# A change to a kernel

A Trainium2 kernel in raw Bass. Each change is traced through the code before it is run; then its result is given, and at the end why.

## The inputs

From the reference program:

~~~python
kernel_name = 'mk_vit_tower_d2_tok_img1024_r4_d17c4e'
~~~

The reference program's inputs, by name, type and shape:

~~~text
x: float32 [16, 3, 96, 96]
L0_tok_W: float32 [256, 768]
L0_tok_b: float32 [256]
L0_tok_cls_token: float32 [1, 1, 256]
L0_tok_pos_embed: float32 [1, 37, 256]
L0_attn_W_kv: float32 [256, 64]
L0_attn_g_kv: float32 [64]
L0_attn_W_kdec: float32 [64, 256]
L0_attn_W_vdec: float32 [64, 256]
L0_attn_W_q: float32 [256, 128]
L0_attn_W_qdec: float32 [128, 256]
L0_attn_W_krope: float32 [256, 512]
L0_attn_W_qrope: float32 [128, 512]
L0_attn_W_o: float32 [256, 256]
L0_ffn_shared_up: float32 [1, 256, 1024]
L0_ffn_shared_down: float32 [1, 1024, 256]
L0_ffn_routed_up: float32 [8, 256, 1024]
L0_ffn_routed_down: float32 [8, 1024, 256]
L0_ffn_router_w: float32 [256, 8]
L1_attn_w_in: float32 [256, 256]
L1_attn_w_x: float32 [256, 96]
L1_attn_w_dt: float32 [64, 256]
L1_attn_b_dt: float32 [256]
L1_attn_A_log: float32 [256, 16]
L1_attn_Dp: float32 [256]
L1_ffn_gate_weight: float32 [64, 256]
L1_ffn_e_bias: float32 [64]
L1_ffn_w1: float32 [64, 128, 256]
L1_ffn_w2: float32 [64, 256, 128]
L1_ffn_w3: float32 [64, 128, 256]
L1_ffn_shared_gate: float32 [256, 256]
L1_ffn_shared_up: float32 [256, 256]
L1_ffn_shared_down: float32 [256, 256]
~~~

## The kernel

This version passes the check below. Parts that the changes do not touch are left out, as marked.

~~~python
from contextlib import ExitStack
import numpy as np
import concourse.bass as bass
from concourse import mybir
F32 = mybir.dt.float32
BF16 = mybir.dt.bfloat16
ALU = mybir.AluOpType
ACT = mybir.ActivationFunctionType
AX = mybir.AxisListType
P = 128
B = 16
T = 37
NT = B * T
NTILE = -(-NT // P)
ROWS = [min(P, NT - P * t) for t in range(NTILE)]
NPAD = NTILE * P
HALF = NT // 2
D = 256
KP = 768 // P
LN_EPS = 1e-5
RMS_EPS = 1e-6
NH, HD, RD = 16, 16, 32
R_KV, R_Q = 64, 128
SCALE = float(HD + RD) ** -0.5
IMGS = 3
GR = IMGS * T
GROUPS = [(g * GR, min(GR, NT - g * GR)) for g in range(-(-NT // GR))]
NG = len(GROUPS)
MASKED = -1e30
SCR_ROPE = 16 * NT + NG * NH * 32 + 4 * NT + 2 * NT + 4 * P
# ... lines 31 to 34 left out
SHARED = SLOTS0
TS = 2 * P
ITEMS0 = (K0 * NT + (E0 - 1) * (TS - 1)) // TS
CHUNKS = -(-NT // TS)
NS = 16
R_DT = 64
DT_MIN, DT_MAX = 0.001, 0.1
E1, F1 = 66, 128
NR1, NGRP, TOPG, TOPK = 64, 8, 4, 8
CAP = 256
SCALE1 = 2.5
SLOTS1 = 3
NI = 72
W1C = 2 * 2 * F1 + D
REMOVED = -3e38
def vit_tower(nc, A, out):
    ctx = ExitStack()
    with ctx:
        def sb(name, shape, dt=F32):
            return ctx.enter_context(nc.sbuf_tensor(name, shape, dt))
        def sem(name):
            return ctx.enter_context(nc.semaphore(name))
        PS = ctx.enter_context(nc.psum_tensor("PS", [P, 8, 512], F32))
# ... lines 58 to 64 left out
        ident = sb("ident", [P, P])
        identb = sb("identb", [P, P], BF16)
        onesb = sb("onesb", [P, P], BF16)
        upperb = sb("upperb", [P, P], BF16)
        maskb = sb("maskb", [GR, 4, GR], BF16)
        ones64 = sb("ones64", [R_KV, R_KV])
        before = sb("before", [P, 8, 8])
# ... lines 72 to 88 left out
        SCR = 22800
        scratch = sb("scratch", [P, SCR])
        def views(*shapes):
            at, out_ = 0, []
            for rows, shape in shapes:
                n = int(np.prod(shape))
                v = scratch[0:rows, at:at + n]
                if len(shape) > 1:
                    names = "abcd"[:len(shape)]
                    v = v.rearrange(f"p ({' '.join(names)}) -> p {' '.join(names)}",
                                    **{c: s for c, s in zip(names[1:], shape[1:])})
                out_.append(v)
                at += n
            assert at <= SCR, at
            return out_
        w0up = sb("w0up", [P, SLOTS0 + 1, 2, F0])
        w0dn = sb("w0dn", [P, SLOTS0 + 1, FT0, D])
        w0flat = w0up[:, :, :, :].rearrange("p s c f -> p (s c f)")
        patches = w0flat[:, 0:KP * NT].rearrange("p (k n) -> p k n", k=KP)
        wtok = w0dn[:, 0, 0:KP, :]
        rowsel = w0dn[0:T + 2, 1, 0:3, :].rearrange("p a b -> p (a b)")[:, 0:NT]
        posb = w0dn[0:T + 2, 2, 0, :]
        (qk, vpad, OT, kvn, qc, wkac, rt) = views(
            (P, (2, 4, 2, NT)), (GR, (NG, NH, 32)), (P, (4, NT)), (R_KV, (NT,)), (P, (NT,)), (R_KV, (4, P)),
            (P, (2, 4, NT)))
        rope_at = SCR_ROPE
        prob = scratch[0:GR, rope_at:rope_at + 3 * 8 * GR].rearrange("p (b h n) -> p b h n", b=3, h=8)
        probT = scratch[0:GR, rope_at + 3 * 8 * GR:rope_at + 5 * 8 * GR].rearrange("p (b h n) -> p b h n", b=2, h=8)
        kv_sb, sq, rms, rrms = (w0flat[0:R_KV, 3072 + k * NT:3072 + (k + 1) * NT] for k in range(4))
        wkar = w0flat[:, 0:1024].rearrange("p (c m n) -> p c m n", c=2, m=4)
        wkbr = w0flat[:, 1024:2048].rearrange("p (c m n) -> p c m n", c=2, m=4)
        wqa = w0flat[:, 2048:2560].rearrange("p (m n) -> p m n", m=4)
        wqb = w0flat[:, 2560:3072].rearrange("p (m n) -> p m n", m=4)
        mx = sb("mx", [GR, NH])
        rsum = sb("rsum", [GR, NH])
        (hT0, xe, xeT, ysb, yg) = views((P, (FT0, NT)), (P, (SLOTS0, 2 * D)), (P, (2, 2, TS)), (P, (2, 2 * D)),
                                        (P, (K0, NTILE, D)))
        by_expert = nc.dram_tensor("by_expert", (ITEMS0 + SLOTS0, 2, P, D), F32, kind="Internal").ap()
        zeros = sb("zeros", [P, D])
        chosen0b = sb("chosen0b", [P, NTILE, 8], BF16)
        nitems = sb("nitems", [P, 8])
        upto_items = sb("upto_items", [P, 8])
        first_slot = sb("first_slot", [P, 8])
        ones8 = sb("ones8", [P, 8])
        slot_of = sb("slot_of", [P, NTILE, 8])
        slots8 = sb("slots8", [P, NTILE, 8])
        slots = sb("slots", [P, K0, NTILE], mybir.dt.uint32)
        gate_k = sb("gate_k", [P, K0, NTILE])
        item_cmp = sb("item_cmp", [1, ITEMS0 + SLOTS0, 8])
        place2 = sb("place2", [1, ITEMS0 // SLOTS0])
        item_e = sb("item_e", [1, ITEMS0 + SLOTS0])
        items = sb("items", [1, ITEMS0 + SLOTS0 + 1], mybir.dt.int32)
        lg0 = sb("lg0", [P, NTILE, 8])
        p0 = sb("p0", [P, NTILE, 8])
        r5 = sb("r5", [P, NTILE])
# ... lines 144 to 146 left out
        BA = 4
# ... lines 148 to 180 left out
        attn_in = sem("attn_in")
        attn2_in = sem("attn2_in")
        route_in = sem("route_in")
        scan_in = sem("scan_in")
        embed_mm = sem("embed_mm")
        dve_step = sem("dve_step")
        act_step = sem("act_step")
        var_ready = sem("var_ready")
        std_ready = sem("std_ready")
        xn_ready = sem("xn_ready")
        xT_mm = sem("xT_mm")
        xT_lo = sem("xT_lo")
        xT_hi = sem("xT_hi")
        kv_mm, kv_ready, sq_ready, ms_mm, rms_ready, kvn_ready = (
            sem(n) for n in ("kv_mm", "kv_ready", "sq_ready", "ms_mm", "rms_ready", "kvn_ready"))
        qc_mm, qc_ready = sem("qc_mm"), sem("qc_ready")
        rope_mm, rope_read, rope_done = sem("rope_mm"), sem("rope_read"), sem("rope_done")
        v_mm, v_ready, v_ones = sem("v_mm"), sem("v_ready"), sem("v_ones")
        s_mm, s_shift, p_ready = sem("s_mm"), sem("s_shift"), sem("p_ready")
        exp_ready, sums_ready = sem("exp_ready"), sem("sums_ready")
        pt_mm, pt_ready = sem("pt_mm"), sem("pt_ready")
        pv_mm, o_ready, wo_mm = sem("pv_mm"), sem("o_ready"), sem("wo_mm")
        h_attn = sem("h_attn")
        r0_mm, r0_shift, r0_exp = sem("r0_mm"), sem("r0_shift"), sem("r0_exp")
        up_in = [sem(f"up_in{s}") for s in range(SLOTS0 + 1)]
        dn_in = [sem(f"dn_in{s}") for s in range(SLOTS0 + 1)]
        zeros_ready, chosen0_ready, pos0_mm = (
            sem(n) for n in ("zeros_ready", "chosen0_ready", "pos0_mm"))
        items_ready, slots_ready, sorted_out = sem("items_ready"), sem("slots_ready"), sem("sorted_out")
        xe_in = [sem(f"xe_in{s}") for s in range(SLOTS0)]
        y_out = [sem(f"y_out{s}") for s in range(SLOTS0)]
        yg_in = [sem(f"yg_in{t}") for t in range(NTILE)]
        y_all_out = sem("y_all_out")
        xeT_mm, xeT_ready = sem("xeT_mm"), sem("xeT_ready")
        up_mm, gelu_done, y_mm, y_taken = sem("up_mm"), sem("gelu_done"), sem("y_mm"), sem("y_taken")
        u_mm, u_ready, dtl_mm, dtl_ready = sem("u_mm"), sem("u_ready"), sem("dtl_mm"), sem("dtl_ready")
        b_mm, b_ready, c_mm, c_ready = sem("b_mm"), sem("b_ready"), sem("c_mm"), sem("c_ready")
        dt_mm, sp_abs, sp_ln, sp_max = sem("dt_mm"), sem("sp_abs"), sem("sp_ln"), sem("sp_max")
        dt_ready, dtu_ready, a_exp, a_ready = sem("dt_ready"), sem("dtu_ready"), sem("a_exp"), sem("a_ready")
        c3_ready, inp3_ready = sem("c3_ready"), sem("inp3_ready")
        g_mm, inp_ready, ring_ready, du_ready = sem("g_mm"), sem("inp_ready"), sem("ring_ready"), sem("du_ready")
        barA_ready, ib_mm, cb_mm, scanned = sem("barA_ready"), sem("ib_mm"), sem("cb_mm"), sem("scanned")
        hc_ready, hc_used, yscan_mm = sem("hc_ready"), sem("hc_used"), sem("yscan_mm")
        r1_mm, sig_ready, chosen_ready, pos_mm = sem("r1_mm"), sem("sig_ready"), sem("chosen_ready"), sem("pos_mm")
        w1_in = [sem(f"w1_in{s}") for s in range(SLOTS1)]
        count_mm, active_ready, place_mm, onehot_ready, lists_mm, lists_ready = (
            sem(n) for n in ("count_mm", "active_ready", "place_mm", "onehot_ready", "lists_mm", "lists_ready"))
        gu_mm, silu_ready, hT_ready = sem("gu_mm"), sem("silu_ready"), sem("hT_ready")
        y1_mm, y1_taken, out_done = sem("y1_mm"), sem("y1_taken"), sem("out_done")
        block = ctx.enter_context(nc.Block())
        YG = [(0, 1), (2, 3), (4,)]
        @block.sync
        def _(sp):
            for k in range(KP):
                sp.dma_start(patches[:, k, :], A["patchesT"][k]).then_inc(patch_in[k], 16)
                sp.dma_start(wtok[:, k, :], A["W_tok"][k]).then_inc(patch_in[k], 16)
            sp.dma_start(rowsel, A["rowsel"]).then_inc(pos_in, 16)
            sp.dma_start(posb, A["posb"]).then_inc(pos_in, 16)
            sp.dma_start(ident[:, :], A["ident"]).then_inc(ident_in, 16)
            for dst, name in ((wkv[:, :, :], "wkv"), (wq[:, :, :], "wq"), (g_kv[:, :], "g_kv"),
                              (ones64[:, :], "ones64"), (wkac, "wkac"), (cosT[:, :], "cosT"),
                              (sinT[:, :], "sinT"), (wvdec[:, :], "wvdec"), (wo[:, :, :], "wo"),
                              (maskb[:, :, :], "maskb"), (identb[:, :], "identb")):
                sp.dma_start(dst, A[name]).then_inc(attn_in, 16)
            sp.wait_ge(embed_mm, NTILE)
            for dst, name in ((wqa, "wqa"), (wqb, "wqb"), (wkar, "wkar"), (wkbr, "wkbr")):
                sp.dma_start(dst, A[name]).then_inc(attn2_in, 16)
            for dst, name in ((rw0[:, :, :], "rw0"), (gw1[:, :, :], "gw1"), (e_bias[:, :], "e_bias"),
                              (before[:, :, :], "before"), (onesb[:, :], "onesb"), (upperb[:, :], "upperb"),
                              (validb[:, :], "validb"), (upto[:, :], "upto"), (place[:, :], "place"),
                              (numbers[:, :], "numbers")):
                sp.dma_start(dst, A[name]).then_inc(route_in, 16)
            for dst, name in ((w_in[:, :, :], "w_in"), (w_x[:, :, :], "w_x"), (w_dt[:, :], "w_dt"),
                              (b_dt[:, :], "b_dt"), (a_log[:, :, :], "a_log"), (d_p[:, :], "d_p"),
                              (sel[:, :, :], "sel")):
                sp.dma_start(dst, A[name]).then_inc(scan_in, 16)
            sp.dma_start(w0dn[:, SHARED], A["w0dn"][0]).then_inc(dn_in[SHARED], 16)
            sp.wait_ge(rope_mm, 8)
            sp.dma_start(w0up[:, SHARED], A["w0up"][0]).then_inc(up_in[SHARED], 16)
            for s in range(2):
                sp.dma_start(w1s[:, s, :], A["w1"][NR1 + s]).then_inc(w1_in[s], 16)
            sp.wait_ge(items_ready, 1)
            iters0 = sp.value_load(items[0:1, ITEMS0 + SLOTS0:ITEMS0 + SLOTS0 + 1], min_val=2, max_val=ITEMS0 // SLOTS0)
            for s in range(SLOTS0):
                e = sp.value_load(items[0:1, s:s + 1], min_val=1, max_val=E0 - 1)
                sp.dma_start(w0up[:, s], A["w0up"][e]).then_inc(up_in[s], 16)
                sp.dma_start(w0dn[:, s], A["w0dn"][e]).then_inc(dn_in[s], 16)
            with sp.Fori(0, iters0 - 1) as i:
                for s in range(SLOTS0):
                    e = sp.value_load(items[0:1, bass.ds(i * SLOTS0 + (SLOTS0 + s), 1)], min_val=1, max_val=E0 - 1)
                    sp.wait_ge(up_mm, i * (SLOTS0 * 4) + (FT0 + (s + 1) * 4))
                    sp.dma_start(w0up[:, s], A["w0up"][e]).then_inc(up_in[s], 16)
                    sp.wait_ge(y_mm, i * SLOTS0 + (3 + s + 1))
                    sp.dma_start(w0dn[:, s], A["w0dn"][e]).then_inc(dn_in[s], 16)
            sp.wait_ge(lists_ready, 1)
            iters = sp.value_load(lists[0:1, 2 * NI:2 * NI + 1], min_val=2, max_val=-(-NR1 // SLOTS1))
            for s in range(SLOTS1):
                if s < 2:
                    sp.wait_ge(y1_mm, 3 * (s + 1))
                e = sp.value_load(lists[0:1, s:s + 1], min_val=0, max_val=NR1 - 1)
                sp.dma_start(w1s[:, s, :], A["w1"][e]).then_inc(w1_in[s], 16)
            with sp.Fori(0, iters - 1) as i:
                for s in range(SLOTS1):
                    e = sp.value_load(lists[0:1, bass.ds(i * SLOTS1 + (SLOTS1 + s), 1)], min_val=0, max_val=NR1 - 1)
                    sp.wait_ge(y1_mm, i * (SLOTS1 * 3) + (6 + (s + 1) * 3))
                    sp.dma_start(w1s[:, s, :], A["w1"][e]).then_inc(w1_in[s], 16)
            for t in range(NTILE):
                sp.wait_ge(y1_taken, iters * (3 * SLOTS1) + (6 + t // 2 + 1))
                sp.dma_start(out[t * P:t * P + ROWS[t], :], h[0:ROWS[t], t, :]).then_inc(out_done, 16)
            sp.wait_ge(out_done, 16 * NTILE)
        @block.gpsimd
        def _(pool):
            nc.gpsimd.memset(vpad[:, :, :, HD:32], 0.0).then_inc(v_ones, 1)
            nc.gpsimd.memset(zeros[:, :], 0.0).then_inc(zeros_ready, 1)
            for idx in range(8):
                which, m = idx // 4, idx % 4
                pool.wait_ge(rope_read, idx + 1)
                r = rt[:, idx % 2]
                nc.gpsimd.tensor_tensor(qk[:, which, m, 0, :], r[:, 0, :], r[:, 1, :], ALU.subtract)
                nc.gpsimd.tensor_tensor(qk[:, which, m, 1, :], r[:, 2, :], r[:, 3, :], ALU.add).then_inc(rope_done, 1)
            pool.wait_ge(zeros_ready, 1)
            rows_by_expert = by_expert.rearrange("i j p d -> (i j p) d")
            part = (ITEMS0 + SLOTS0) * TS // SLOTS0
            for s in range(SLOTS0):
                pool.dma_start(rows_by_expert[s * part:(s + 1) * part].rearrange("(p r) d -> p r d", p=P),
                               zeros[:, :].unsqueeze(1).broadcast_to([P, part // P, D])).then_inc(y_out[s], 16)
            for u in range(2 * NG):
                rows = GROUPS[u // 2][1]
                x = u % 2
                pool.wait_ge(sums_ready, u + 1)
                nc.gpsimd.tensor_tensor(prob[0:rows, u % 3, :, 0:rows], prob[0:rows, u % 3, :, 0:rows],
                                        rsum[0:rows, 8 * x:8 * x + 8].unsqueeze(2).broadcast_to([rows, 8, rows]),
                                        ALU.mult).then_inc(p_ready, 1)
            pool.wait_ge(items_ready, 1)
            iters0 = pool.value_load(items[0:1, ITEMS0 + SLOTS0:ITEMS0 + SLOTS0 + 1], min_val=2, max_val=ITEMS0 // SLOTS0)
            for s in range(SLOTS0):
                pool.wait_ge(y_out[s], 16)
            pool.wait_ge(slots_ready, 1)
            for t in range(NTILE):
                for k in range(K0):
                    nc.gpsimd.indirect_dma_start(
                        rows_by_expert, bass.IndirectOffsetOnAxis(ap=slots[0:ROWS[t], k, t:t + 1], axis=0),
                        xn[0:ROWS[t], t, :], None).then_inc(sorted_out, 16)
            pool.wait_ge(sorted_out, 16 * NTILE * K0)
            for s in range(SLOTS0):
                pool.dma_start(xe[:, s, :].rearrange("p (j d) -> p j d", j=2),
                               by_expert[s].rearrange("j p d -> p j d")).then_inc(xe_in[s], 16)
            with pool.Fori(0, iters0) as i:
                for s in range(SLOTS0):
                    pool.wait_ge(xeT_mm, i * SLOTS0 + (s + 1))
                    pool.dma_start(xe[:, s, :].rearrange("p (j d) -> p j d", j=2),
                                   by_expert[i * SLOTS0 + (SLOTS0 + s)].rearrange("j p d -> p j d")).then_inc(xe_in[s], 16)
                    pool.wait_ge(y_taken, i * SLOTS0 + (6 + s + 1))
                    pool.dma_start(by_expert[i * SLOTS0 + s].rearrange("j p d -> p j d"),
                                   ysb[:, s, :].rearrange("p (j d) -> p j d", j=2)).then_inc(y_out[s], 16)
            for s in range(SLOTS0):
                pool.wait_ge(xe_in[s], iters0 * 16 + 16)
            for s in range(SLOTS0):
                pool.wait_ge(y_out[s], iters0 * 16 + 16)
            pool.sem_inc(y_all_out, 1)
            pool.wait_ge(y_all_out, 1)
            for t in range(NTILE):
                for k in range(K0):
                    nc.gpsimd.indirect_dma_start(
                        yg[0:ROWS[t], k, t, :], None, rows_by_expert,
                        bass.IndirectOffsetOnAxis(ap=slots[0:ROWS[t], k, t:t + 1], axis=0)).then_inc(yg_in[t], 16)
        @block.scalar
        def _(act):
            steps = [0]
            def link(ins):
                steps[0] += 1
                ins.then_inc(act_step, 1)
                act.wait_ge(act_step, steps[0])
            def layernorm(l):
                act.wait_ge(var_ready, l + 1)
                nc.scalar.activation(std[:, :], mv[:, :, 1], ACT.Sqrt, bias=LN_EPS).then_inc(std_ready, 1)
                act.wait_ge(xT_mm, l + 1)
                nc.scalar.copy(xT[:, 1, :], PS[:, 2:4, :].rearrange("p b n -> p (b n)")[:, 0:NPAD]).then_inc(xT_hi, 1)
            layernorm(0)
            act.wait_ge(qc_mm, 1)
            nc.scalar.copy(qc.rearrange("p (b n) -> p b n", b=2), PS[:, 2:4, 0:HALF]).then_inc(qc_ready, 1)
            act.wait_ge(kv_ready, 1)
            nc.scalar.activation(sq, kv_sb, ACT.Square).then_inc(sq_ready, 1)
            act.wait_ge(ms_mm, 1)
            nc.scalar.activation(rms.rearrange("p (b n) -> p b n", b=2), PS[0:R_KV, 4:6, 0:HALF], ACT.Sqrt,
                                 bias=RMS_EPS).then_inc(rms_ready, 1)
            act.wait_ge(v_ones, 1)
            for i in range(NG // 2):
                act.wait_ge(v_mm, i + 1)
                rows = GR if i < NG // 2 - 1 else None
                if rows:
                    nc.scalar.copy(vpad[:, 2 * i:2 * i + 2, :, 0:HD],
                                   PS[0:GR, 4 + i, :].rearrange("p (g h d) -> p g h d", g=2, h=NH)).then_inc(v_ready, 1)
                else:
                    last = GROUPS[-1][1]
                    nc.scalar.copy(vpad[:, 2 * i, :, 0:HD],
                                   PS[0:GR, 4 + i, 0:D].rearrange("p (h d) -> p h d", h=NH))
                    nc.scalar.copy(vpad[0:last, 2 * i + 1, :, 0:HD],
                                   PS[0:last, 4 + i, D:2 * D].rearrange("p (h d) -> p h d", h=NH)).then_inc(v_ready, 1)
            def exps(u):
                rows = GROUPS[u // 2][1]
                p = prob[0:rows, u % 3, :, 0:rows]
                act.wait_ge(s_shift, u + 1)
                nc.scalar.activation(p, p, ACT.Exp, scale=SCALE).then_inc(exp_ready, 1)
            exps(0)
            exps(1)
            exps(2)
            for kind, unit in SCHEDULE:
                g, x = divmod(unit, 2)
                c0, rows = GROUPS[g]
                if kind == "P":
                    if unit >= 2:
                        act.wait_ge(pv_mm, unit - 1)
                    for q in range(2):
                        k = 2 * unit + q
                        act.wait_ge(pt_mm, k + 1)
                        nc.scalar.copy(probT[0:rows, x, 4 * q:4 * q + 4, 0:rows],
                                       PS[0:rows, 4 + k % 3, 0:4 * GR].rearrange("p (c n) -> p c n", c=4)[:, :, 0:rows]).then_inc(pt_ready, 1)
                elif kind == "S":
                    exps(unit)
                elif kind == "V" and x:
                    act.wait_ge(pv_mm, unit + 1)
                    nc.scalar.copy(OT[:, :, c0:c0 + rows],
                                   PS[:, 7, 0:4 * GR].rearrange("p (m n) -> p m n", m=4)[:, :, 0:rows]).then_inc(o_ready, 1)
            layernorm(1)
            act.wait_ge(r0_shift, 1)
            nc.scalar.activation(lg0[:, :, :], lg0[:, :, :], ACT.Exp).then_inc(r0_exp, 1)
            for f in range(FT0):
                z = f % 2
                act.wait_ge(up_mm, f + 1)
                nc.scalar.activation(hT0[:, f, :].rearrange("p (b n) -> p b n", b=2),
# ... lines 412 to 424 left out
            for c in range(2):
                last = nc.scalar.copy(u[:, c, :].rearrange("p (b n) -> p b n", b=2), PS[:, 2 * c:2 * c + 2, 0:HALF])
            last.then_inc(u_ready, 1)
            act.wait_ge(dtl_mm, 1)
            nc.scalar.copy(dtl.rearrange("p (b n) -> p b n", b=2), PS[0:R_DT, 4:6, 0:HALF]).then_inc(dtl_ready, 1)
            act.wait_ge(b_mm, 1)
            nc.scalar.copy(bT.rearrange("p (b n) -> p b n", b=2), PS[0:NS, 6:8, 0:HALF]).then_inc(b_ready, 1)
            act.wait_ge(c_mm, 1)
            nc.scalar.copy(cT.rearrange("p (b n) -> p b n", b=2), PS[0:NS, 4:6, 0:HALF]).then_inc(c_ready, 1)
            act.wait_ge(sp_max, 1)
            link(nc.scalar.activation(spa, spb, ACT.Abs))
# ... lines 436 to 452 left out
            def silu_of(x):
                for n in range(2):
                    act.wait_ge(gu_mm, x * 2 + (n + 1))
                    nc.scalar.activation(silu_g[:, n, :], PS[:, 2 * n, 0:HALF], ACT.Silu).then_inc(silu_ready, 1)
# ... lines 457 to 464 left out
        def _(dve):
            steps = [0]
            def step(ins):
                steps[0] += 1
                ins.then_inc(dve_step, 1)
            def settle():
                dve.wait_ge(dve_step, steps[0])
            def link(ins):
                step(ins)
                settle()
# ... lines 475 to 488 left out
            def rank_of(score):
                sj = score.unsqueeze(2).broadcast_to([P, NTILE, 8, 8])
                se = score.unsqueeze(3).broadcast_to([P, NTILE, 8, 8])
                step(nc.vector.tensor_tensor(cmp_gt[:, :, :, :], sj, se, ALU.is_gt))
                link(nc.vector.tensor_tensor(cmp_eq[:, :, :, :], sj, se, ALU.is_equal))
                link(nc.vector.tensor_tensor(cmp_eq[:, :, :, :].rearrange("p t e j -> p t (e j)"),
                                             cmp_eq[:, :, :, :].rearrange("p t e j -> p t (e j)"),
                                             before[:, :, :].rearrange("p e j -> p (e j)").unsqueeze(1).broadcast_to([P, NTILE, 64]),
                                             ALU.mult))
                link(nc.vector.tensor_tensor(cmp_gt[:, :, :, :], cmp_gt[:, :, :, :], cmp_eq[:, :, :, :], ALU.add))
                link(nc.vector.tensor_reduce(rank[:, :, :], cmp_gt[:, :, :, :], AX.X, ALU.add))
# ... lines 500 to 503 left out
            for t in range(NTILE):
                dve.wait_ge(embed_mm, t + 1)
                step(nc.vector.tensor_copy(h[0:ROWS[t], t, :], PS[0:ROWS[t], t, 0:D]))
            settle()
# ... lines 508 to 514 left out
            dve.wait_ge(attn_in, 11 * 16)
            nc.vector.scalar_tensor_tensor(kvn, kv_sb, g_kv[:, 0:1], rrms, ALU.mult, ALU.mult).then_inc(kvn_ready, 1)
            def table(tab):
                return tab[:, :].unsqueeze(1).broadcast_to([P, 8, T])
            for idx in range(8):
                b0 = 4 * (idx % 2)
                dve.wait_ge(rope_mm, idx + 1)
                if idx >= 2:
                    dve.wait_ge(rope_done, idx - 1)
                for j, (src, tab) in enumerate(((0, cosT), (2, sinT), (2, cosT), (0, sinT))):
                    for n in range(2):
# ... lines 526 to 529 left out
            def shift_scores(u):
                g, x = divmod(u, 2)
                rows = GROUPS[g][1]
                m8 = mx[0:rows, 8 * x:8 * x + 8].rearrange("p (j m) -> p j m", j=2)
                S = PS[0:rows, 2 * x:2 * x + 2, 0:4 * GR].rearrange("p j (m n) -> p j m n", m=4)[:, :, :, 0:rows]
                dve.wait_ge(s_mm, u + 1)
                link(nc.vector.tensor_reduce(m8, S, AX.X, ALU.max))
                if u >= 3:
                    dve.wait_ge(pt_mm, 2 * (u - 3) + 2)
                nc.vector.tensor_tensor(prob[0:rows, u % 3, :, 0:rows].rearrange("p (j m) n -> p j m n", j=2), S,
                                        m8.unsqueeze(3).broadcast_to([rows, 2, 4, rows]), ALU.subtract).then_inc(s_shift, 1)
            def sums(u):
                rows = GROUPS[u // 2][1]
                rs = rsum[0:rows, 8 * (u % 2):8 * (u % 2) + 8]
                dve.wait_ge(exp_ready, u + 1)
                if u >= 2:
                    dve.wait_ge(p_ready, u - 1)
                link(nc.vector.tensor_reduce(rs, prob[0:rows, u % 3, :, 0:rows], AX.X, ALU.add))
                nc.vector.reciprocal(rs, rs).then_inc(sums_ready, 1)
            shift_scores(0)
            for unit in range(1, 2 * NG):
                shift_scores(unit)
                sums(unit - 1)
            sums(2 * NG - 1)
            for t in range(NTILE):
                dve.wait_ge(wo_mm, t + 1)
# ... lines 556 to 560 left out
            def over_e(v, n=8):
                return v[:, :].unsqueeze(2).broadcast_to([P, NTILE, n])
            link(nc.vector.tensor_reduce(r5[:, :], logits, AX.X, ALU.max))
            nc.vector.tensor_tensor(lg0[:, :, :], logits, over_e(r5), ALU.subtract).then_inc(r0_shift, 1)
# ... lines 565 to 637 left out
            def split3(parts, x):
                link(nc.vector.tensor_copy(parts[0:NS, :], x))
                link(nc.vector.tensor_tensor(rest[:, 0, :], x, parts[0:NS, :], ALU.subtract))
                link(nc.vector.tensor_copy(parts[32:32 + NS, :], rest[:, 0, :]))
                link(nc.vector.tensor_copy(mid_b[:, :], rest[:, 0, :]))
                link(nc.vector.tensor_tensor(rest[:, 1, :], rest[:, 0, :], mid_b[:, :], ALU.subtract))
                return nc.vector.tensor_copy(parts[64:64 + NS, :], rest[:, 1, :])
            dve.wait_ge(c_ready, 1)
            split3(c3, cT).then_inc(c3_ready, 1)
# ... lines 647 to 669 left out
            IB = PS[:, 3:5, :].rearrange("p b n -> p (b n)")[:, 0:NT]
            CB = PS[:, 5:7, :].rearrange("p b n -> p (b n)")[:, 0:NT]
# ... lines 672 to 692 left out
            def hidden(x):
                for n in range(2):
                    dve.wait_ge(silu_ready, x * 2 + (n + 1))
                    nc.vector.tensor_tensor(hT1[:, n * HALF:(n + 1) * HALF], silu_g[:, n, :], PS[:, 2 * n + 1, 0:HALF],
                                            ALU.mult).then_inc(hT_ready, 1)
            def add_output(x, gate):
                for grp, tiles in enumerate(YG):
                    dve.wait_ge(y1_mm, x * 3 + (grp + 1))
                    dve.wait_ge(y1_taken, x * 3 + (grp + 1))
                    for t in tiles:
                        y = PS[0:ROWS[t], 4 + grp, (t % 2) * D:(t % 2 + 1) * D]
                        if gate is None:
                            last = nc.vector.tensor_tensor(h[0:ROWS[t], t, :], y, h[0:ROWS[t], t, :], ALU.add)
                        else:
                            last = nc.vector.scalar_tensor_tensor(h[0:ROWS[t], t, :], y, gate(t), h[0:ROWS[t], t, :],
                                                                  ALU.mult, ALU.add)
                    last.then_inc(y1_taken, 1)
# ... lines 710 to 769 left out
        def _(pe):
            mm = nc.tensor.matmul
            def transpose_xn(l):
                if l == 0:
                    pe.wait_ge(ident_in, 16)
                for t in range(NTILE):
                    pe.wait_ge(xn_ready, NTILE * l + t + 1)
                    for c in range(2):
                        last = nc.tensor.transpose(PS[:, 2 * c + t // 4, (t % 4) * P:(t % 4 + 1) * P],
                                                   xn[:, t, c * P:(c + 1) * P], ident[:, :])
                last.then_inc(xT_mm, 1)
                pe.wait_ge(xT_lo, l + 1)
                pe.wait_ge(xT_hi, l + 1)
            def half(n):
                return slice(n * HALF, (n + 1) * HALF)
            for k in range(KP):
                pe.wait_ge(patch_in[k], 32)
                for t in range(NTILE):
                    mm(PS[0:ROWS[t], t, 0:D], patches[:, k, t * P:t * P + ROWS[t]], wtok[:, k, :], start=(k == 0), stop=False)
            pe.wait_ge(pos_in, 32)
            for t in range(NTILE):
                mm(PS[0:ROWS[t], t, 0:D], rowsel[:, t * P:t * P + ROWS[t]], posb, start=False, stop=True).then_inc(embed_mm, 1)
            transpose_xn(0)
            pe.wait_ge(attn_in, 11 * 16)
# ... lines 794 to 802 left out
            for n in range(2):
                last = mm(PS[0:R_KV, 4 + n, 0:HALF], ones64[:, :], sq[:, half(n)], start=True, stop=True)
            last.then_inc(ms_mm, 1)
            pe.wait_ge(qc_ready, 1)
            pe.wait_ge(attn2_in, 4 * 16)
            for idx in range(8):
# ... lines 809 to 812 left out
                    pe.wait_ge(rope_read, idx - 1)
                if idx == 4:
                    pe.wait_ge(kvn_ready, 1)
                for n in range(2):
                    if which == 0:
                        mm(PS[:, b0 + n, 0:HALF], wqa[:, m, :], qc[:, half(n)], start=True, stop=True)
                        last = mm(PS[:, b0 + 2 + n, 0:HALF], wqb[:, m, :], qc[:, half(n)], start=True, stop=True)
                    else:
                        mm(PS[:, b0 + n, 0:HALF], wkac[:, m, :], kvn[:, half(n)], start=True, stop=False)
                        for c in range(2):
                            mm(PS[:, b0 + n, 0:HALF], wkar[:, c, m, :], xT[:, c, half(n)], start=False, stop=c == 1)
                        for c in range(2):
                            last = mm(PS[:, b0 + 2 + n, 0:HALF], wkbr[:, c, m, :], xT[:, c, half(n)], start=c == 0, stop=c == 1)
                last.then_inc(rope_mm, 1)
            pe.wait_ge(rope_read, 8)
            for g, (c0, rows) in enumerate(GROUPS):
                last = mm(PS[0:rows, 4 + g // 2, (g % 2) * D:(g % 2 + 1) * D], kvn[:, c0:c0 + rows], wvdec[:, :],
                          start=True, stop=True)
                if g % 2:
                    last.then_inc(v_mm, 1)
            pe.wait_ge(rope_done, 8)
            def scores_of(u):
                g, x = divmod(u, 2)
                c0, rows = GROUPS[g]
                if u >= 2:
                    pe.wait_ge(s_shift, u - 1)
                for j in (2 * x, 2 * x + 1):
                    S = PS[0:rows, j, 0:4 * GR].rearrange("p (m n) -> p m n", m=4)
                    for m in range(4):
                        for ab in range(2):
                            mm(S[:, m, 0:rows], qk[32 * j:32 * j + 32, 0, m, ab, c0:c0 + rows],
                               qk[32 * j:32 * j + 32, 1, m, ab, c0:c0 + rows], start=(m == 0 and ab == 0), stop=False,
                               skip_group_check=True)
                    last = mm(S[:, :, 0:rows], identb[0:rows, 0:rows], maskb[0:rows, :, 0:rows], start=False, stop=True,
                              skip_group_check=True)
                last.then_inc(s_mm, 1)
            def transpose_p(u):
                rows = GROUPS[u // 2][1]
                pe.wait_ge(p_ready, u + 1)
                for q in range(2):
                    k = 2 * u + q
                    if k >= 3:
                        pe.wait_ge(pt_ready, k - 2)
                    for y in range(4):
                        last = nc.tensor.transpose(PS[0:rows, 4 + k % 3, y * GR:y * GR + rows], prob[0:rows, u % 3, 4 * q + y, 0:rows],
                                                   ident[0:rows, 0:rows])
                    last.then_inc(pt_mm, 1)
            def times_v(u):
                g, x = divmod(u, 2)
                rows = GROUPS[g][1]
                if x == 0 and g:
                    pe.wait_ge(o_ready, g)
                pe.wait_ge(pt_ready, 2 * u + 2)
                for y in range(8):
                    j, m = 2 * x + y // 4, y % 4
                    last = mm(PS[32 * j:32 * j + 32, 7, m * GR:m * GR + rows], vpad[0:rows, g, 4 * m + j, :],
                              probT[0:rows, x, y, 0:rows], start=True, stop=True)
                last.then_inc(pv_mm, 1)
            scores_of(0)
            scores_of(1)
            scores_of(2)
            pe.wait_ge(v_ready, 3)
            for kind, unit in SCHEDULE:
                {"P": transpose_p, "S": scores_of, "V": times_v}[kind](unit)
            pe.wait_ge(o_ready, NG)
            for t in range(NTILE):
                for m in range(4):
                    last = mm(PS[0:ROWS[t], t, 0:D], OT[:, m, t * P:t * P + ROWS[t]], wo[:, m, :], start=m == 0, stop=m == 3)
                last.then_inc(wo_mm, 1)
            transpose_xn(1)
            pe.wait_ge(route_in, 10 * 16)
            for t in range(NTILE):
                for c in range(2):
                    last = mm(PS[:, 7, 8 * t:8 * t + 8], xT[:, c, t * P:(t + 1) * P], rw0[:, c, :], start=c == 0, stop=c == 1)
            last.then_inc(r0_mm, 1)
            pe.wait_ge(up_in[SHARED], 16)
            for f in range(FT0):
                z = f % 2
                if f >= 2:
                    pe.wait_ge(gelu_done, f - 1)
                for n in range(2):
                    for c in range(2):
# ... lines 895 to 897 left out
                if f == FT0 // 2:
                    pe.wait_ge(chosen0_ready, 1)
                    for t in range(NTILE):
                        for e in range(t):
                            mm(PS[:, 7, 64 + 8 * t:72 + 8 * t], onesb[:, :], chosen0b[:, e, :], start=e == 0, stop=False)
                        mm(PS[:, 7, 64 + 8 * t:72 + 8 * t], upperb[:, :], chosen0b[:, t, :], start=t == 0, stop=True)
                    for t in range(NTILE):
                        last = mm(PS[:, 7, 112:120], onesb[:, :], chosen0b[:, t, :], start=t == 0, stop=t == NTILE - 1)
                    last.then_inc(pos0_mm, 1)
            pe.wait_ge(dn_in[SHARED], 16)
            for grp, tiles in enumerate(YG):
                pe.wait_ge(y_taken, grp + 1)
                for t in tiles:
                    for f in range(FT0):
                        if t == 0:
                            pe.wait_ge(gelu_done, f + 1)
                        last = mm(PS[0:ROWS[t], 4 + grp, (t % 2) * D:(t % 2 + 1) * D],
                                  hT0[:, f, t * P:t * P + ROWS[t]], w0dn[:, SHARED, f, :], start=f == 0, stop=f == FT0 - 1)
                last.then_inc(y_mm, 1)
            def transpose_item(s):
                for j in range(2):
                    for c in range(2):
                        last = nc.tensor.transpose(PS[:, 7, c * TS + j * P:c * TS + (j + 1) * P],
                                                   xe[:, s, j * D + c * P:j * D + (c + 1) * P], ident[:, :])
                last.then_inc(xeT_mm, 1)
# ... lines 923 to 926 left out
            with pe.Fori(0, iters0) as i:
                for s in range(SLOTS0):
# ... lines 929 to 940 left out
                    for j in range(2):
                        for f in range(FT0):
                            if j == 0 and f % 2 == 0:
                                pe.wait_ge(gelu_done, i * (SLOTS0 * 4) + (FT0 + s * 4 + f // 2 + 1))
                            last = mm(PS[:, 4 + s, j * D:(j + 1) * D], hT0[:, f, s * TS + j * P:s * TS + (j + 1) * P],
                                      w0dn[:, s, f, :], start=f == 0, stop=f == FT0 - 1)
                    last.then_inc(y_mm, 1)
            transpose_xn(2)
# ... lines 949 to 955 left out
            def project(bank, rows, w, done):
                for n in range(2):
                    for k in range(2):
                        last = mm(PS[0:rows, bank + n, 0:HALF], w_x[:, k, w:w + rows], u[:, k, half(n)], start=k == 0, stop=k == 1)
                last.then_inc(done, 1)
# ... lines 961 to 963 left out
            for c in range(2):
                for n in range(2):
                    last = mm(PS[:, 2 * c + n, 0:HALF], w_dt[:, c * P:(c + 1) * P], dtl[:, half(n)], start=True, stop=True)
            last.then_inc(dt_mm, 1)
            project(4, NS, R_DT + NS, c_mm)
# ... lines 969 to 975 left out
            for bank in range(3):
                mm(PS[:, bank, :], zerosb[:, 0:P], zerosb[:, :], start=True, stop=False, skip_group_check=True)
            pe.wait_ge(du_ready, 1)
            def add_to_y(src, c):
                for t in range(NTILE):
                    last = mm(PS[0:ROWS[t], t // 2, (t % 2) * D + c * P:(t % 2) * D + (c + 1) * P],
                              src[:, t * P:t * P + ROWS[t]], ident[:, :], start=False, stop=False, skip_group_check=True)
                return last
            def broadcast(bank, row, n, done):
                mm(PS[:, bank, 0:512], sel[:, n, :], row[:, 0:512], start=True, stop=True)
                mm(PS[:, bank + 1, 0:NT - 512], sel[:, n, :], row[:, 512:NT], start=True, stop=True).then_inc(done, 1)
            for c in range(2):
                add_to_y(du[:, c, :], c)
# ... lines 989 to 1003 left out
            for bank in range(3):
                last = mm(PS[:, bank, :], zerosb[:, 0:P], zerosb[:, :], start=False, stop=True, skip_group_check=True)
            last.then_inc(yscan_mm, 1)
            transpose_xn(3)
# ... lines 1008 to 1011 left out
            def expert_up(s, x):
                for n in range(2):
                    for j in range(2):
                        for c in range(2):
                            w = (2 * j + c) * F1
                            last = mm(PS[:, 2 * n + j, 0:HALF], w1s[:, s, w:w + F1], xT[:, c, half(n)], start=c == 0, stop=c == 1)
                    last.then_inc(gu_mm, 1)
            def expert_down(s, x):
                for grp, tiles in enumerate(YG):
                    pe.wait_ge(hT_ready, x * 2 + (1 if grp == 0 else 2))
                    pe.wait_ge(y1_taken, x * 3 + (grp + 1))
                    for t in tiles:
                        last = mm(PS[0:ROWS[t], 4 + grp, (t % 2) * D:(t % 2 + 1) * D],
                                  hT1[:, t * P:t * P + ROWS[t]], w1s[:, s, 4 * F1:4 * F1 + D], start=True, stop=True)
                    last.then_inc(y1_mm, 1)
            for x in range(2):
# ... lines 1028 to 1036 left out
            for t in range(NTILE):
                for s in range(t):
                    mm(PS[:, 7, NR1 * t:NR1 * (t + 1)], onesb[:, :], chosenb[:, s, :], start=s == 0, stop=False)
                last = mm(PS[:, 7, NR1 * t:NR1 * (t + 1)], upperb[:, :], chosenb[:, t, :], start=t == 0, stop=True)
            last.then_inc(pos_mm, 1)
            pe.wait_ge(active_ready, 1)
            mm(PS[0:NR1, 6, 256:257], upto[:, :], activeb[:, :], start=True, stop=True).then_inc(place_mm, 1)
            pe.wait_ge(onehot_ready, 1)
            for k in range(2):
                mm(PS[0:1, 6, 256 + k * NI:256 + (k + 1) * NI], numbers[:, k:k + 1], onehot[:, :], start=True, stop=True)
            mm(PS[0:1, 7, 384:384 + NI], numbers[:, 2:3], onehot[:, :], start=True, stop=True).then_inc(lists_mm, 1)
            pe.wait_ge(lists_ready, 1)
            iters = pe.value_load(lists[0:1, 2 * NI:2 * NI + 1], min_val=2, max_val=-(-NR1 // SLOTS1))
# ... lines 1050 to 1054 left out
SCHEDULE = []
for _u in range(2 * NG):
    SCHEDULE.append(("P", _u))
    if _u + 3 < 2 * NG:
        SCHEDULE.append(("S", _u + 3))
    SCHEDULE.append(("V", _u))
def shape_constants():
# ... lines 1062 to 1067 left out
    rowsel[T + 1, n] = n % T != 0
    r = np.arange(GR)
    ok = (r[:, None] // T == r[None, :] // T) & (r[None, :] <= r[:, None])
    inv = (1.0 / 10000.0 ** (np.arange(0, RD, 2, dtype=np.float32) / RD)).astype(f)
# ... lines 1072 to 1079 left out
    before = np.broadcast_to(np.tril(np.ones((8, 8), f), -1), (P, 8, 8))
    valid = (np.arange(NPAD) < NT).astype(f).reshape(NTILE, P).T
    e = np.arange(NR1, dtype=f)
    return dict(validb=valid.astype(bf), upto=np.triu(np.ones((NR1, NR1), f)).astype(bf),
                place=np.ascontiguousarray(np.broadcast_to(np.arange(1, NI + 1, dtype=f), (NR1, NI))),
                numbers=np.stack([e, e + 1, np.ones(NR1, f)], 1),
                rowsel=rowsel, ident=np.eye(P, dtype=f), identb=np.eye(P, dtype=f).astype(bf),
                onesb=np.ones((P, P), bf), upperb=np.triu(np.ones((P, P), f), 1).astype(bf),
                maskb=np.ascontiguousarray(np.broadcast_to(np.where(ok, 0.0, MASKED).astype(f)[:, None, :], (GR, 4, GR))).astype(bf),
                ones64=np.full((R_KV, R_KV), 1.0 / R_KV, f), cosT=cosT, sinT=sinT, sel=sel,
                before=np.ascontiguousarray(before))
def rows_first(w, k=P):
    return w.reshape(w.shape[0] // k, k, w.shape[1]).transpose(1, 0, 2)
def head_quads(w, width, parts):
    o = np.zeros((w.shape[0], 4, 4, 32), w.dtype)
    w4 = w.reshape(w.shape[0], 4, 4, width)
    for (a, b), at in parts:
        o[:, :, :, at:at + b - a] = w4[:, :, :, a:b]
    return o.reshape(w.shape[0], 4, 128)
def kernel(**inputs):
    import concourse.bacc as bacc
    from concourse.bass_utils import run_bass_kernel_spmd
    I = {k: np.asarray(v) for k, v in inputs.items()}
# ... lines 1103 to 1128 left out
    a["w0up"] = up.reshape(E0, 2, P, F0).transpose(0, 2, 1, 3)
    a["w0dn"] = dn.reshape(E0, FT0, P, D).transpose(0, 2, 1, 3)
    a["w_in"] = rows_first(I["L1_attn_w_in"])
    a["w_x"] = rows_first(I["L1_attn_w_x"])
# ... lines 1133 to 1142 left out
    def gated(w):
        return w.transpose(0, 2, 1).reshape(E1, 2, P, F1).transpose(0, 2, 1, 3).reshape(E1, P, 2 * F1)
    a["w1"] = np.concatenate([gated(w1), gated(w3), w2.transpose(0, 2, 1)], 2)
    a.update(shape_constants())
    nc = bacc.Bacc("TRN2", target_bir_lowering=False, num_devices=1)
    arrays, aps = {}, {}
    for name, v in a.items():
        v = np.ascontiguousarray(v)
        arrays[f"in_{name}"] = v
        aps[name] = nc.dram_tensor(f"in_{name}", v.shape, mybir.dt.from_np(v.dtype), kind="ExternalInput").ap()
    out = nc.dram_tensor("out_0", (NT, D), F32, kind="ExternalOutput").ap()
    vit_tower(nc, aps, out)
    r = run_bass_kernel_spmd(nc, [arrays], core_ids=[0])
    return np.asarray(r.results[0]["out_0"]).reshape(B, T, D)
~~~

## The check

Each version is built for the chip and then run in the instruction-level simulator with its race detector on. The run must end, and the outputs must be finite and agree with the reference within bounds. A version can fail by a data race, a semaphore race, a deadlock, NaN or inf, wrong values, a read of memory that it has not written, or a refusal by the build. The simulator fills memory that was never written with NaN and refuses most reads of bytes that still belong to an earlier tile. The race detector takes semaphore waits and drains, with what follows from them, as order. Queue order serves between TensorE's matmuls and transposes, except in the row-tile case below; on another engine it does not order a compute instruction's write after an earlier compute instruction's read, whatever the distance. It also counts as data races, when nothing orders them, two engines on one PSUM bank and 32-partition quadrant, reads included; two matmuls from different row tiles of one tiling mode into one bank and quadrant; and two Pool instructions in which different Q7 cores both read or both write the same 16 partitions, the cores being counted from each operand's start partition. A wait on an engine's compute instruction covers its earlier compute instructions. Most reads of SBUF or PSUM bytes last written under another tensor's name are refused, padding included.

## Change 1, to the kernel above

~~~diff
--- before.py
+++ after.py
@@ -114,6 +114,8 @@
         rope_at = SCR_ROPE
         prob = scratch[0:GR, rope_at:rope_at + 3 * 8 * GR].rearrange("p (b h n) -> p b h n", b=3, h=8)
         probT = scratch[0:GR, rope_at + 3 * 8 * GR:rope_at + 5 * 8 * GR].rearrange("p (b h n) -> p b h n", b=2, h=8)
+        keys = [v[:, 0:8 * 4 * GR].rearrange("p (m j n) -> p m j n", m=8, j=4)
+                for v in (w0dn[:, 0:2].rearrange("p s f d -> p (s f d)"), w0flat)]
         kv_sb, sq, rms, rrms = (w0flat[0:R_KV, 3072 + k * NT:3072 + (k + 1) * NT] for k in range(4))
         wkar = w0flat[:, 0:1024].rearrange("p (c m n) -> p c m n", c=2, m=4)
         wkbr = w0flat[:, 1024:2048].rearrange("p (c m n) -> p c m n", c=2, m=4)
@@ -204,6 +206,7 @@
         r0_mm, r0_shift, r0_exp = sem("r0_mm"), sem("r0_shift"), sem("r0_exp")
         up_in = [sem(f"up_in{s}") for s in range(SLOTS0 + 1)]
         dn_in = [sem(f"dn_in{s}") for s in range(SLOTS0 + 1)]
+        keys_zero, keys_act, keys_pool = sem("keys_zero"), sem("keys_act"), sem("keys_pool")
         zeros_ready, chosen0_ready, pos0_mm = (
             sem(n) for n in ("zeros_ready", "chosen0_ready", "pos0_mm"))
         items_ready, slots_ready, sorted_out = sem("items_ready"), sem("slots_ready"), sem("sorted_out")
@@ -229,6 +232,10 @@
         y1_mm, y1_taken, out_done = sem("y1_mm"), sem("y1_taken"), sem("out_done")
         block = ctx.enter_context(nc.Block())
         YG = [(0, 1), (2, 3), (4,)]
+        def spread_keys(copy, g, j):
+            c0, rows = GROUPS[g]
+            r = slice(32 * j, 32 * j + 32)
+            return copy(keys[g % 2][r, :, j, 0:rows], qk[r, 1, :, :, c0:c0 + rows].rearrange("p m a n -> p (m a) n"))
         @block.sync
         def _(sp):
             for k in range(KP):
@@ -292,12 +299,26 @@
         def _(pool):
             nc.gpsimd.memset(vpad[:, :, :, HD:32], 0.0).then_inc(v_ones, 1)
             nc.gpsimd.memset(zeros[:, :], 0.0).then_inc(zeros_ready, 1)
+            pool.wait_ge(embed_mm, NTILE)
+            nc.gpsimd.memset(keys[0], 0.0)
             for idx in range(8):
                 which, m = idx // 4, idx % 4
                 pool.wait_ge(rope_read, idx + 1)
                 r = rt[:, idx % 2]
                 nc.gpsimd.tensor_tensor(qk[:, which, m, 0, :], r[:, 0, :], r[:, 1, :], ALU.subtract)
                 nc.gpsimd.tensor_tensor(qk[:, which, m, 1, :], r[:, 2, :], r[:, 3, :], ALU.add).then_inc(rope_done, 1)
+            pool.wait_ge(rope_mm, 8)
+            pool.wait_ge(kvn_ready, 1)
+            nc.gpsimd.memset(keys[1], 0.0).then_inc(keys_zero, 1)
+            pool.wait_ge(keys_zero, 1)
+            pool.wait_ge(rope_done, 8)
+            def keys_of(g):
+                if g >= 2:
+                    pool.wait_ge(s_mm, 2 * g - 2)
+                spread_keys(nc.gpsimd.tensor_copy, g, 2)
+                spread_keys(nc.gpsimd.tensor_copy, g, 3).then_inc(keys_pool, 1)
+            keys_of(0)
+            keys_of(1)
             pool.wait_ge(zeros_ready, 1)
             rows_by_expert = by_expert.rearrange("i j p d -> (i j p) d")
             part = (ITEMS0 + SLOTS0) * TS // SLOTS0
@@ -307,6 +328,8 @@
             for u in range(2 * NG):
                 rows = GROUPS[u // 2][1]
                 x = u % 2
+                if x == 0 and u // 2 + 2 < NG:
+                    keys_of(u // 2 + 2)
                 pool.wait_ge(sums_ready, u + 1)
                 nc.gpsimd.tensor_tensor(prob[0:rows, u % 3, :, 0:rows], prob[0:rows, u % 3, :, 0:rows],
                                         rsum[0:rows, 8 * x:8 * x + 8].unsqueeze(2).broadcast_to([rows, 8, rows]),
@@ -377,11 +400,22 @@
                                    PS[0:GR, 4 + i, 0:D].rearrange("p (h d) -> p h d", h=NH))
                     nc.scalar.copy(vpad[0:last, 2 * i + 1, :, 0:HD],
                                    PS[0:last, 4 + i, D:2 * D].rearrange("p (h d) -> p h d", h=NH)).then_inc(v_ready, 1)
+            def keys_of(g):
+                if g >= 2:
+                    act.wait_ge(s_mm, 2 * g - 2)
+                spread_keys(nc.scalar.copy, g, 0)
+                spread_keys(nc.scalar.copy, g, 1).then_inc(keys_act, 1)
             def exps(u):
+                if u % 2 and u // 2 + 2 < NG:
+                    keys_of(u // 2 + 2)
                 rows = GROUPS[u // 2][1]
                 p = prob[0:rows, u % 3, :, 0:rows]
                 act.wait_ge(s_shift, u + 1)
                 nc.scalar.activation(p, p, ACT.Exp, scale=SCALE).then_inc(exp_ready, 1)
+            act.wait_ge(rope_done, 8)
+            act.wait_ge(keys_zero, 1)
+            keys_of(0)
+            keys_of(1)
             exps(0)
             exps(1)
             exps(2)
@@ -836,15 +870,14 @@
                 c0, rows = GROUPS[g]
                 if u >= 2:
                     pe.wait_ge(s_shift, u - 1)
-                for j in (2 * x, 2 * x + 1):
-                    S = PS[0:rows, j, 0:4 * GR].rearrange("p (m n) -> p m n", m=4)
-                    for m in range(4):
-                        for ab in range(2):
-                            mm(S[:, m, 0:rows], qk[32 * j:32 * j + 32, 0, m, ab, c0:c0 + rows],
-                               qk[32 * j:32 * j + 32, 1, m, ab, c0:c0 + rows], start=(m == 0 and ab == 0), stop=False,
-                               skip_group_check=True)
-                    last = mm(S[:, :, 0:rows], identb[0:rows, 0:rows], maskb[0:rows, :, 0:rows], start=False, stop=True,
-                              skip_group_check=True)
+                if x == 0:
+                    pe.wait_ge(keys_act, g + 1)
+                    pe.wait_ge(keys_pool, g + 1)
+                for m in (2 * x, 2 * x + 1):
+                    S = PS[0:rows, m, 0:4 * GR].rearrange("p (j n) -> p j n", j=4)[:, :, 0:rows]
+                    for ab in range(2):
+                        mm(S, qk[:, 0, m, ab, c0:c0 + rows], keys[g % 2][:, 2 * m + ab, :, 0:rows], start=ab == 0, stop=False)
+                    last = mm(S, identb[0:rows, 0:rows], maskb[0:rows, :, 0:rows], start=False, stop=True)
                 last.then_inc(s_mm, 1)
             def transpose_p(u):
                 rows = GROUPS[u // 2][1]
@@ -864,8 +897,8 @@
                     pe.wait_ge(o_ready, g)
                 pe.wait_ge(pt_ready, 2 * u + 2)
                 for y in range(8):
-                    j, m = 2 * x + y // 4, y % 4
-                    last = mm(PS[32 * j:32 * j + 32, 7, m * GR:m * GR + rows], vpad[0:rows, g, 4 * m + j, :],
+                    m, j = 2 * x + y // 4, y % 4
+                    last = mm(PS[32 * j:32 * j + 32, 7, m * GR:m * GR + rows], vpad[0:rows, g, 8 * x + y, :],
                               probT[0:rows, x, y, 0:rows], start=True, stop=True)
                 last.then_inc(pv_mm, 1)
             scores_of(0)
~~~

### Trace

1. Hunks in order.
- H1: `keys[0]` is a view of `w0dn[:, 0:2]` columns 0..3551, `keys[1]` a view of `w0flat` columns 0..3551 (8·4·111 = 3552), shape [128, 8, 4, 111].
- H2: semaphores `keys_zero`, `keys_act`, `keys_pool`.
- H3: `spread_keys` copies 32 partitions of `qk[:, 1]` into block j of `keys[g % 2]`.
- H4: Pool memsets both buffers and runs `keys_of(0)`, `keys_of(1)` for j = 2, 3.
- H5: Pool `keys_of(u//2+2)` at even u.
- H6: ScalarE `keys_of` for j = 0, 1; later groups from `exps(u)` at odd u.
- H7: `scores_of` uses full 128-row matmuls into bank m, with waits on `keys_act` and `keys_pool`.
- H8: `times_v` swaps m and j.

2. Sizes. NT = 592, GR = 111, NG = 6; groups start at 0, 111, …, 555, and the last has 37 rows. No new SBUF tensor is added. `FT0` and `F0` are left out. `wtok = w0dn[:, 0, 0:KP, :]` forces FT0 ≥ 6, and two slots hold 3552 columns once FT0 ≥ 7; `pe.wait_ge(gelu_done, ... f // 2 + 1)` with four counts per slot fits FT0 = 8, giving 4096. `w0flat` already carries `rrms` up to 3072 + 4·592 = 5440, so 3552 fits.

3. Are the copy operands legal? `qk[r, 1, :, :, c0:c0+rows]` has m step 2·592 and a step 592, so `(m a)` merges to 8 with step 592. The destination has step 444. Both are SBUF, with equal start partitions 0, 32, 64 or 96. Pool copies start source and destination at the same partition, so each Q7 core reads and writes its own 16 partitions, counted alike.

4. Does the `keys[0]` memset overwrite live data? It covers `wtok`, and `rowsel` in slot 1. Their readers are the embedding matmuls, closed by `pool.wait_ge(embed_mm, NTILE)`. `posb` and the SHARED slot lie in slot 2 or above (SLOTS0 is 2 by `ysb`'s shape), outside the view. The memset has no increment, but `keys_zero` sits on a later Pool instruction, and a wait covers the engine's earlier ones.

5. Does the `keys[1]` memset overwrite live data? Columns 0..3071 hold `wkar`, `wkbr`, `wqa`, `wqb`, read by the rope matmuls: `pool.wait_ge(rope_mm, 8)`. Columns 3072..3551 lie within `kv_sb` (3072..3663). VectorE reads it for `kvn`: `pool.wait_ge(kvn_ready, 1)`. ScalarE's Square read precedes `sq_ready`, which feeds the `ms_mm` matmul ahead of the rope matmuls in TensorE's queue; that `sq_ready` wait falls in left-out lines. The SHARED `w0up` DMA targets slot 2, starting at 4·F0, past 3552 for F0 = 128·FT0 = 1024.

6. Zeros before copies. Pool waits `keys_zero` and `rope_done` 8; ScalarE waits both too. The Q7 warning in the Trainium skill, GPSIMD Engine Reference, that consecutive Pool instructions are no barrier between cores, is met by those waits. Two `spread_keys` calls on Pool: j = 2 writes partitions 64..95 and j = 3 writes 96..127, disjoint 16-partition groups. Across groups, j = 2 always starts at 64 with the same core count. The following multiply on `prob[0:rows]` touches partitions 64..110 from start 0, so under the detector's count cores 4..6 serve them, whereas the copy j = 2 counts them as cores 0..1.

7. Does that count as a race? The check flags two Pool instructions in which different Q7 cores both read or both write the same 16 partitions. It names partitions, not bytes. The copy j = 2 has both operands at start 64: partitions 64..79 fall to core 0. The multiply writes `prob` partitions 64..79 as core 4. Both read and both write those partitions. Is anything ordering them? In the loop, u = 0: `keys_of(2)` issues the copies, then `pool.wait_ge(sums_ready, 1)`, then the multiply. `sums_ready` 1 follows from `exp_ready` 1, `s_shift` 1, `s_mm` 1, which followed `keys_pool` 1 only. So the copies of group 0 are covered; those of group 1 (`keys_pool` 2) and group 2 (`keys_pool` 3) are not. TensorE waits `keys_pool` 2 in `scores_of(2)`, giving `s_mm` 3; VectorE runs `sums(0)` after `shift_scores(1)`, which waits `s_mm` 2 only. The group-2 copies are certainly unordered against the u = 0 multiply, since `scores_of(4)` follows `transpose_p(1)`, which needs `p_ready` 2. No Pool self-wait on `keys_pool` exists.

8. The two copies against each other. Copy j = 2 gives core 0 partitions 64..79, copy j = 3 gives core 0 partitions 96..111; no partition is shared, so that pair is clean. Copy j = 3 against the multiply: partitions 96..110 are core 0 in one and core 6 in the other, a second instance of step 7. The reverse direction also appears: the multiply at u = 1 is followed by `keys_of(3)`, waiting `s_mm` 4. `scores_of(3)` follows `transpose_p(0)`, covering `p_ready` 1 only, so multiply u = 1 is unordered with those copies. The bytes differ in every case; whether the rule needs overlapping bytes is not stated, and as worded it does not.

9. Buffer reuse. Group g overwrites `keys[g%2]`, last read by units 2g−4 and 2g−3; `s_mm ≥ 2g−2` covers both. Off-diagonal blocks stay zero. The last group reads only columns 0:37.

10. Deadlock? Pool u = 0 needs `s_mm` 2, which needs `keys` 1: met. `scores_of(4)` needs `keys_act` 3 from `exps(1)`: early. `scores_of(6)` (after P3) needs `keys_act` 4 from `exps(3)` (after P0, `s_mm` 4) and `keys_pool` 4 at u = 2 (`s_mm` 4): met, and P2 needs only what follows. `scores_of(10)` needs `exps(7)` and Pool u = 6, `s_mm` 8, issued after P4: no cycle.

11. Later overwrite of `keys`. Expert DMAs into slots 0, 1 wait `items_ready`, downstream of all attention through `wo_mm`; closed.

12. PSUM. Output [rows, 4, rows] with step 111 stays within 444 columns of one bank; `start=ab == 0` opens one group per bank. For x = 0 banks 0, 1; for x = 1 banks 2, 3, as `shift_scores` reads. `times_v`: head 8x + y = 4m + j, landing in quadrant j, column block m as before. Values agree.

13. Weighing. Reuse, deadlock, layout and PSUM close. The open place is step 7: Pool copies starting at partitions 64 and 96 stand beside Pool multiplies starting at 0 with no wait between, on every schedule. If the detector keys on partitions as worded, it reports a data race; if it requires shared bytes, the version passes, since every byte-sharing pair is waited. The forecast is a data race.

Verdict before the run: it fails with a data race (chance of passing: 45 in 100).

### Result

The version failed with a data race.

~~~text
RaceCondition: Serialization hazard (Pool instruction with Q7 core 0 reading SBUF partitions 64-79 then Pool instruction with Q7 core 4 reading SBUF partitions 64-79): the earlier instruction is Pool instruction #32 and engine Pool is only synchronized with Pool instructions through #27 when the current instruction issues; two Q7 cores both reading, or both writing, the same 16 SBUF partitions at the same time can corrupt data and hang the Pool engine (seen on trn2 hardware). Make the Pool engine wait for the earlier instruction's completion before it issues the current one.
Earlier instruction:
I-410 :  PL TensorCopy wait:S[s_mm]>=2 out=[dt.float32@w0dn_set+393438:[[6144, 32], [444, 8], [1, 111]]] in=[dt.float32@scratch_set+1464158:[[22800, 32], [592, 8], [1, 111]]] 
Current instruction:
I-413 :  PL TensorTensor wait:S[sums_ready]>=1 out=[dt.float32@scratch_set+16608:[[22800, 111], [1, 888]]] in=[dt.float32@scratch_set+16608:[[22800, 111], [1, 888]], dt.float32@rsum_set:[[16, 111], [1, 8], [0, 111]]] op=AluOpType.mult  update:S[p_ready]++1
~~~

## Trying a fix

Step 7 found it: I-410, waiting `s_mm` 2, is group 2's j = 2 copy (core 0, partitions 64-79); I-413 is multiply u = 0 (core 4). Step 8 adds the reverse order. Pool needs a `keys_pool` wait after copies and a `p_ready` wait before them.

~~~diff
--- before.py
+++ after.py
@@ -316,6 +316,9 @@
                 if g >= 2:
                     pool.wait_ge(s_mm, 2 * g - 2)
+                if g >= 3:
+                    pool.wait_ge(p_ready, 2 * g - 4)
                 spread_keys(nc.gpsimd.tensor_copy, g, 2)
                 spread_keys(nc.gpsimd.tensor_copy, g, 3).then_inc(keys_pool, 1)
+                pool.wait_ge(keys_pool, g + 1)
             keys_of(0)
             keys_of(1)
~~~

Before `keys_of(g)` in the loop exactly 2g - 4 multiplies have been issued, and after it g + 1 copy pairs, so both waits name only Pool work already issued and cannot deadlock. The count on j = 3 covers j = 2. Copies of different groups use the same cores. The remaining risk is a hidden fault elsewhere, such as in left-out lines or the new score matmuls; the trace closes buffer reuse, layout and PSUM, so passing is likely. Chance of passing: 86 in 100.

The patched version passed the check.

The pass shows that no reported race remains with both waits in place (not run on a chip). The patch cures the fault with completion waits. It gives up the overlap of Pool's key copies with the neighbouring multiplies. The `keys_pool` wait that ends `keys_of(0)` is more than needed, since `keys_of(1)` uses the same cores and ends in its own wait. No run tested the `p_ready` wait alone.

## Why change 1 failed

The deciding rule comes from the check and the message: two Pool instructions in which different Q7 cores both read, or both write, the same 16 partitions need a completion wait or an explicit drain between them, whether or not they share bytes. Before the change every Pool compute operand started at partition 0, so each partition fell to the same core.

The message says that such a pair can corrupt data and hang the Pool engine, as seen on trn2 hardware; the simulator run does not test that.

The trace in hindsight. Step 7 decided the case, naming the reported pair. The result settles the doubt of steps 8 and 13: the detector goes by partitions, not bytes.

The message's row of 6144 = 3·8·256 agrees with FT0 = 8 and SLOTS0 = 2, which steps 2 and 4 inferred without the defining lines. Step 5 (`F0`, the `sq_ready` wait) and step 11 (`items_ready` following `wo_mm`) rested on left-out lines; the patched version keeps those places unchanged and passes. Step 8's reverse pair is what the added `p_ready` wait orders, though no run reported that pair.

To carry over. When a change adds a Pool compute instruction, list the Pool compute instructions before and after it that start at another partition and, like it, read the same 16 partitions, or, like it, write them. Find a completion wait or an explicit drain between the two instructions of each such pair, even where the bytes differ.
